# A change to a kernel

A Trainium2 kernel in raw Bass. Each change is traced through the code before it is run; then its result is given, and at the end why.

## The inputs

The reference program's inputs, by name, type and shape:

~~~text
x: float32 [6250, 128]
src: int32 [106250]
dst: int32 [106250]
edge_attr_64: float32 [106250, 64]
L0_gnn_W1: float32 [3, 128, 256]
L0_gnn_b1: float32 [3, 256]
L0_gnn_gamma: float32 [3, 256]
L0_gnn_beta: float32 [3, 256]
L0_gnn_W2: float32 [3, 256, 128]
L0_gnn_b2: float32 [3, 128]
L1_gnn_nw0: float32 [64, 128]
L1_gnn_ew0: float32 [64, 64]
L1_gnn_fnw0: float32 [128, 128]
L1_gnn_fnb0: float32 [128]
L1_gnn_few0: float32 [128, 128]
L1_gnn_feb0: float32 [128]
L1_gnn_g0: float32 [128]
L1_gnn_b0: float32 [128]
L1_gnn_nw1: float32 [64, 128]
L1_gnn_ew1: float32 [64, 128]
L1_gnn_fnw1: float32 [128, 128]
L1_gnn_fnb1: float32 [128]
L1_gnn_few1: float32 [128, 128]
L1_gnn_feb1: float32 [128]
L1_gnn_g1: float32 [128]
L1_gnn_b1: float32 [128]
L1_gnn_nw2: float32 [64, 128]
L1_gnn_ew2: float32 [64, 128]
L1_gnn_fnw2: float32 [128, 128]
L1_gnn_fnb2: float32 [128]
L1_gnn_few2: float32 [128, 128]
L1_gnn_feb2: float32 [128]
L1_gnn_g2: float32 [128]
L1_gnn_b2: float32 [128]
~~~

## The kernel

This version passes the check below. Parts that the changes do not touch are left out, as marked.

~~~python
from contextlib import ExitStack
import concourse.bass as bass
from concourse import mybir
F32, I32, BF16 = mybir.dt.float32, mybir.dt.int32, mybir.dt.bfloat16
ALU = mybir.AluOpType
ACT = mybir.ActivationFunctionType
AX = mybir.AxisListType.X
N, E, D, DE, HID, HALF = 6250, 106250, 128, 64, 256, 64
ROW = D + HALF
L = 3
P = 128
TILE = 125
SPLIT = TILE // 16 * 16
CH = 250
NCH = N // CH
J = 4
GE = P * J
NG = -(-E // GE)
LAST = E - (NG - 1) * GE
W = P // 3
WW = 2 * W
# ... lines 22 to 24 left out
NPAIR, SLOTS = NG // 2, RING // 2
# ... lines 26 to 33 left out
MATS = ["nw0", "few1", "fnw0", "fnw1", "fnw2", "nw2", "nw1", "ew0", "ew1", "ew2", "few0_e0", "few0_e1", "few0_h"]
class At:
    def __init__(self, base, off):
        self.base, self.off = base, off
    def __sub__(self, lag):
        return At(self.base, self.off - lag)
    def inside(self, n):
        return self.base is not None or 0 <= self.off < n
    def times(self, m, c=0):
        return self.off * m + c if self.base is None else self.base * m + (self.off * m + c)
def pipeline(e, n, unroll, peel, tail, body):
    end = peel + (n - peel - 1) // unroll * unroll
    for i in range(peel):
        body(At(None, i))
    with e.Fori(peel, end, unroll) as base:
        base = e.bass.s_assert_within(base, peel, end - unroll,
                                      skip_runtime_bounds_check_because="the loop counts by its step")
        for u in range(unroll):
            body(At(base, u))
    for i in range(end, n + tail):
        body(At(None, i))
def wait(e, sem, i, m=1, c=None):
    v = i.times(m, m if c is None else c)
    if not isinstance(v, int) or v > 0:
        e.wait_ge(sem, v)
def gnn_kernel(nc, a, out):
    with ExitStack() as ctx:
# ... lines 61 to 66 left out
        x_mid = dram("x_mid", [N, D])
# ... lines 68 to 77 left out
        mid_rows = xT_all[0:TILE, :].rearrange("p (t d) -> p t d", d=D)
        mats = sb("mats", [P, len(MATS) * P])
        lin = {n: mats[:, k * P:(k + 1) * P] for k, n in enumerate(MATS)}
        nw1_pair, ew0_pair, ew1_pair, ew2_pair, few0_h = (lin[n] for n in ("nw1", "ew0", "ew1", "ew2", "few0_h"))
        few0_e = [lin["few0_e0"], lin["few0_e1"]]
        Z0 = sb("Z0", [P, NP])
        Z1, Z2 = acc[:, 0, :], acc[:, 1, :]
        ring = sb("ring", [P, RING, J, 320])
# ... lines 86 to 128 left out
        ps = [ctx.enter_context(nc.psum_tensor(f"ps{i}", [P, 512], F32)) for i in range(8)]
        def cols(i):
            return bass.ds(i.times(CH), CH) if not isinstance(i.times(CH), int) else slice(i.off * CH, (i.off + 1) * CH)
        def rows_of(t, i):
            v = t.rearrange("(c p k) d -> c p k d", p=TILE, k=2)
            return v[i.off, :, :, :] if i.base is None else v[bass.ds(i.times(1), 1), :, :, :].rearrange("o p k d -> (o p) k d")
        def by_node(v):
# ... lines 136 to 145 left out
        def by_sixteens(e, to, of, done, rows=TILE):
            split = rows // 16 * 16
            e.dma_start(to[0:split], of[0:split]).then_inc(done, 16)
            e.dma_start(to[split:rows], of[split:rows]).then_inc(done, 16)
        def begin(e, S):
            e.sem_inc(S("issued"), 1)
# ... lines 152 to 242 left out
        def row_stats(e, S, rows, i, t=None):
# ... lines 244 to 285 left out
        def setup_phase():
            TILES = 2 * NCH
            PART = TILES // 5
            STEP = 4
            STEPS = -(-TILES // STEP)
            FIRST = 6
            hrow = [work[0:TILE, b, 0:STEP * D].rearrange("p (k d) -> p k d", k=STEP) for b in range(4)]
# ... lines 293 to 418 left out
        def bias(l, k):
            return vecs[:, 4 * l + k:4 * l + k + 1]
# ... lines 421 to 445 left out
        def turn_rows(bank, rows, width=P):
# ... lines 447 to 450 left out
        def few0_of(e, bank, t, e0T):
            to = bank[:, :].rearrange("p (h t a q) -> p t h a q", h=2, t=2, a=2)[:, t, :, :, :]
            return e.matmul(to, few0_e[t][:, :], e0T.rearrange("p (h a) q -> p h a q", a=2), start=True, stop=True)
        def edges_general(attr, term):
# ... lines 455 to 469 left out
            def sums(e, S, g):
# ... lines 471 to 520 left out
        def edge_layers_general():
            X, A, T = work[:, 0, :], work[:, 1, :], work[:, 2, :]
# ... lines 523 to 554 left out
            def by_edge(bank, c0):
                return lambda e, S, g: e.activation(own[:, :, c0:c0 + HALF], bank[:, :].rearrange("p (j c) -> p j c", j=J)[:, :, 0:HALF], ACT.Relu)
            def sums(e, S, g):
# ... lines 558 to 560 left out
                def add(c, d):
# ... lines 562 to 585 left out
        def first_indices(e, S):
            for g in range(RING):
                e.activation(idx_ring[:, g, :], src_idx[:, g, :], ACT.Copy).then_inc(S("idx"), 1)
        def next_indices(e, S, i):
            if i.base is not None or i.off + RING < NG:
                e.activation(idx_ring[:, i.off % RING, :].rearrange("p (o j) -> p o j", o=1),
                             src_idx[:, bass.ds(i.times(1, RING), 1), :], ACT.Copy).then_inc(S("idx"), 1)
        def make_onehot(e, i, onehot):
            g = bass.ds(i.times(1), 1)
            to = rel[:, g, :].rearrange("p o j -> p (o j)").rearrange("p (j o) -> p j o", o=1).broadcast_to([P, J, W])
            at = iota_w[:, 0:W].rearrange("p (o w) -> p o w", o=1).broadcast_to([P, J, W])
            return e.tensor_tensor(onehot[:, i.off % RING, :, 0:W], to, at, ALU.is_equal)
        def window_start(e, i):
            return e.value_load(starts[0:1, bass.ds(i.times(1), 1)], min_val=0, max_val=N - 1)
        def edges_phase(layer):
# ... lines 601 to 611 left out
            sums = [flat[:, at + b * 4 * WW:at + (b + 1) * 4 * WW].rearrange("p (k w) -> p k w", k=2) for b in range(SLOTS)]
            by_node = [work[0:WW, 4 + b, 0:wide] for b in range(2)]
# ... lines 614 to 629 left out
            def summed(e, S, k):
                if k.base is not None or k.off >= 0:
                    wait(e, S("sums"), k)
# ... lines 633 to 664 left out
            def act(e, S):
                e.activation(idx_ring[:, :, :], src_idx[:, 0:RING, :], ACT.Copy).then_inc(S("idx"), SLOTS)
                e.activation(acc[:, 0, 0:N], xT, ACT.Copy).then_inc(S("kept"), 1)
# ... lines 668 to 670 left out
                def copy_sums(k):
                    wait(e, S("sums"), k)
                    wait(e, S("turned"), k - 2)
                    e.activation(by_node[k.off % 2], ps[k.off % 2][0:WW, 0:wide], ACT.Copy).then_inc(S("by_node"), 1)
                def step(i):
                    if i.base is None and i.off == LASTPAIR:
                        copy_sums(i - 1)
                    if i.inside(NPAIR):
                        b = i.off % SLOTS
                        parts = halves(i)
                        for h, (lo, hi) in enumerate(parts):
# ... lines 682 to 684 left out
                            e.activation(pair_rows[:, b, lo:hi, D:2 * D], pair_rows[:, b, lo:hi, 0:D], ACT.Exp,
                                         bias=negc[:, :]).then_inc(S("exp"), 2 // len(parts))
                        if i.base is not None or i.off + SLOTS < NPAIR:
                            e.activation(idx_ring[:, 2 * b:2 * b + 2, :], src_idx[:, bass.ds(i.times(2, RING), 2), :],
                                         ACT.Copy).then_inc(S("idx"), 1)
                    if term and (i - 2).inside(NPAIR):
                        k = i - 2
                        for g in range(2):
# ... lines 693 to 695 left out
                            e.activation(term_out[k.off % 2][:, g, :], ps[4 + g][:, :], ACT.Copy).then_inc(S("term"), 1)
# ... lines 697 to 705 left out
            def pe(e, S):
                def step(i):
# ... lines 708 to 720 left out
                    if (i - 1).inside(NPAIR):
# ... lines 722 to 724 left out
                        parts = halves(k)
                        wait(e, S("acc" if term else "by_node"), k - 2)
# ... lines 727 to 729 left out
                        for h, (lo, hi) in enumerate(parts):
                            wait(e, S("mexp"), k, 2, h + 1 if len(parts) == 2 else 2)
# ... lines 732 to 734 left out
                        ins.then_inc(S("sums"), 1)
# ... lines 736 to 743 left out
                    for k in [i - 2, i - 1] if i.base is None and i.off == LASTPAIR else [i - 2]:
                        if not k.inside(NPAIR) or i.base is None and i.off == NPAIR:
                            continue
                        wait(e, S("by_node"), k)
                        wait(e, S("agg0" if attr else "acc"), k - 2)
                        to, rows = turned(k)[0], by_node[k.off % 2]
# ... lines 750 to 765 left out
            def dve(e, S):
# ... lines 767 to 771 left out
                def onehot_of(i):
                    summed(e, S, i - SLOTS)
                    to = rel[:, pair_of(i), :].rearrange("p g j -> p (g j)").rearrange("p (j o) -> p j o", o=1).broadcast_to([P, 2 * J, WW])
                    at = columns.rearrange("p (o w) -> p o w", o=1).broadcast_to([P, 2 * J, WW])
                    e.tensor_tensor(hot[i.off % SLOTS], to, at, ALU.is_equal).then_inc(S("onehot"), 1)
# ... lines 777 to 786 left out
                def add_up(k):
# ... lines 788 to 794 left out
                    if attr:
                        wait(e, S("agg0"), k - 1)
                        to = Z0[0:HALF, bass.ds(w, WW)]
                        e.tensor_tensor(to, to, turned(k)[0][2][0:HALF], ALU.add).then_inc(S("agg0"), 1)
                    wait(e, S("acc"), k)
                    e.reciprocal(aggr[b], sums[b][:, 0, 0:WW]).then_inc(S("over"), 1)
                def divide(k):
                    b = k.off % SLOTS
                    wait(e, S("over"), k)
                    e.tensor_tensor(aggr[b], aggr[b], sums[b][:, 1, 0:WW], ALU.mult).then_inc(S("quot"), 1)
                    if k.base is None and k.off == 0:
                        e.wait_ge(S("kept"), 1)
                def place(k):
# ... lines 808 to 810 left out
                    e.tensor_tensor(acc[:, 0, bass.ds(w, WW)], aggr[k.off % SLOTS], xT_all[:, bass.ds(w, WW)],
                                    ALU.add).then_inc(S("node"), 1)
                def step(i):
# ... lines 814 to 823 left out
                    if i.inside(NPAIR):
                        b = i.off % SLOTS
                        parts = halves(i)
                        for h, (lo, hi) in enumerate(parts):
                            wait(e, S("exp"), i, 2, h + 1 if len(parts) == 2 else 2)
                            m = pair_rows[:, b, lo:hi, 0:D]
                            e.scalar_tensor_tensor(out=m, in0=m, scalar=EPS_MSG, in1=pair_rows[:, b, lo:hi, D:2 * D], op0=ALU.add,
                                                   op1=ALU.mult).then_inc(S("mexp"), 2 // len(parts))
# ... lines 832 to 865 left out
        def nodes_phase(last, whole):
# ... lines 867 to 873 left out
            hrow = [ring[0:TILE, b, 0, 0:2 * D].rearrange("p (k d) -> p k d", k=2) for b in range(4)]
            b2_cols, b2_rows = (spare[:, 3, k * P:k * P + n] for k, n in ((0, TILE), (1, D)))
            def tiles_of(i):
                return slice(2 * i.off, 2 * i.off + 2) if i.base is None else bass.ds(i.times(2), 2)
            def pool(e, S):
                if last:
                    for i in range(NCH):
# ... lines 881 to 885 left out
                        e.tensor_tensor(mid_rows[:, tiles_of(k), :], mid_rows[:, tiles_of(k), :], hrow[i % 4],
                                        ALU.add).then_inc(S("rows"), 1)
# ... lines 888 to 893 left out
            def dve(e, S):
# ... lines 895 to 922 left out
                def last_rows(i):
                    if i.inside(NCH):
                        wait(e, S("W2"), i)
                        wait(e, S("rows"), i - 4)
                        e.tensor_tensor(to_add[i.off % 4], ps[i.off % 4][0:TILE, 0:2 * D].rearrange("p (k d) -> p k d", k=2),
                                        b2_rows[0:TILE, :].rearrange("p (o d) -> p o d", o=1).broadcast_to([TILE, 2, D]),
                                        ALU.add).then_inc(S("with_b2"), 1)
                    if (i - 1).inside(NCH):
                        k = i - 1
                        wait(e, S("with_b2"), k)
                        e.tensor_scalar(hrow[k.off % 4], to_add[k.off % 4], 0.0, None, ALU.max).then_inc(S("x_new"), 1)
                    if (i - 3).inside(NCH):
                        k = i - 3
                        wait(e, S("rows"), k)
                        for t in range(2):
                            row_stats(e, S, mid_rows, k, t).then_inc(S("row_stats"), 1)
                def out_rows(i):
                    if i.inside(NCH):
# ... lines 941 to 945 left out
                        e.tensor_scalar(b, ps[i.off % 4][:, 0:CH], b2[:, :], 0.0, ALU.add, ALU.max).then_inc(S("x_new"), 1)
                    if (i - 2).inside(NCH):
# ... lines 948 to 950 left out
                        e.tensor_copy(hrow[k.off % 4], ps[4 + k.off % 4][0:TILE, 0:2 * D].rearrange("p (k d) -> p k d", k=2)
                                      ).then_inc(S("rows"), 1)
# ... lines 953 to 963 left out
            def act(e, S):
                for n, (at, width) in enumerate(left):
                    e.wait_ge(S("W1"), n + 1)
                    for h in range(2):
                        ins = e.activation(hid[:, h, at:at + width], ps[n % 5][:, h * 256:h * 256 + width], ACT.Identity,
                                           bias=b1[:, h:h + 1])
# ... lines 970 to 973 left out
                def out_rows(i):
                    if i.inside(NCH):
                        wait(e, S("W2"), i - 4)
                        for h in range(2):
                            ins = e.activation(hr[i.off % 4][:, h, :], hid[:, h, cols(i)], ACT.Relu,
                                               bias=sh[:, h:h + 1], scale=sc[:, h:h + 1])
                        ins.then_inc(S("hr"), 1)
                pipeline(e, NCH, 4, 4, 0, out_rows)
                if not last:
                    for i in SHARED:
                        e.wait_ge(S("rows"), i + 1)
                        by_sixteens(e, rows_of(msg_table, At(None, i)), hrow[i % 4], S(TABLE[i % 4]))
            def pe(e, S):
# ... lines 987 to 996 left out
                def last_rows(i):
                    wait(e, S("hr"), i)
                    wait(e, S("with_b2"), i - 4)
                    for t in range(2):
                        for h in range(2):
                            ins = e.matmul(ps[i.off % 4][0:TILE, t * D:(t + 1) * D], hr[i.off % 4][:, h, t:CH:2], W2[:, h, :],
                                           start=(h == 0), stop=(h == 1))
                    ins.then_inc(S("W2"), 1)
                def out_rows(i):
                    if i.inside(NCH):
                        wait(e, S("hr"), i)
                        wait(e, S("x_new"), i - 4)
                        for h in range(2):
                            ins = e.matmul(ps[i.off % 4][:, 0:CH], W2[:, h, :], hr[i.off % 4][:, h, :],
                                           start=(h == 0), stop=(h == 1))
                        ins.then_inc(S("W2"), 1)
                    if (i - 1).inside(NCH):
                        k = i - 1
                        wait(e, S("x_new"), k)
                        wait(e, S("rows"), k - 4)
                        for t in range(2):
                            ins = e.transpose(ps[4 + k.off % 4][0:TILE, t * D:(t + 1) * D],
                                              xc[k.off % 4][:, t:CH:2], ident[:, :])
                        ins.then_inc(S("turn"), 1)
                if last:
                    pipeline(e, NCH, 4, 8, 0, last_rows)
                    return
                pipeline(e, NCH, 4, 8, 1, out_rows)
                shift_pe(e, S)
            def sync(e, S):
                if last:
                    for k in range(5):
# ... lines 1029 to 1039 stand in the diff
                        return
                    wait(e, S("rows"), i)
                    begin(e, S)
                    by_sixteens(e, rows_of(msg_table, i), hrow[i.off % 4], S(TABLE[i.off % 4]))
                for i in range(NCH):
                    step(At(None, i))
                stores(e, S, TABLE, NCH)
            names = "W1 hid issued x_in0 x_in1 x_in2 x_in3 x_in4 b2_cols b2_rows b2_kept with_b2 row_stats x_new x_kept stats scale var root norm W2 turn cmax hr rows".split() + TABLE + SHIFT
# ... lines 1048 to 1052 left out
        def hidden_phase():
            nrow = [ring[0:TILE, 4 + b, 2, 0:2 * D].rearrange("p (k d) -> p k d", k=2) for b in range(4)]
            hrow = [ring[0:TILE, 4 + b, 0:2, 0:ROW] for b in range(4)]
            xc = [work[:, 0, b * 256:b * 256 + CH] for b in range(2)]
            x1 = [work[:, 1 + b // 2, b % 2 * 256:b % 2 * 256 + CH] for b in range(4)]
            kept_parts = onehot[0:TILE, :, :, :].rearrange("p s j w -> p (s j w)")
            parts = [kept_parts[:, b * 3 * ROW:(b + 1) * 3 * ROW].bitcast(BF16).rearrange("p (k q d) -> p k q d", k=2, q=3) for b in range(4)]
            rest = [spare[0:TILE, b, 0:2 * ROW].rearrange("p (k d) -> p k d", k=2) for b in range(2)]
            zero = spare[0:W, 2, 0:3 * ROW // 2].bitcast(BF16)
            def pe(e, S):
                def step(i):
# ... lines 1064 to 1071 left out
                    if (i - 2).inside(NCH):
# ... lines 1073 to 1075 left out
                        e.matmul(ps[2 + k.off % 2][:, 0:CH], lin["nw0"][:, :], xc[k.off % 2], start=True, stop=True).then_inc(S("nw0"), 1)
                    if (i - 3).inside(NCH):
                        k = i - 3
                        wait(e, S("h0"), k)
                        wait(e, S("x1"), k - 1)
                        e.matmul(ps[4][:, 0:CH], lin["fnw0"][:, :], Z0[:, cols(k)], start=True, stop=True).then_inc(S("fnw0"), 1)
                    if (i - 5).inside(NCH):
                        k = i - 5
                        wait(e, S("x1"), k)
                        wait(e, S("h1"), k - 1)
                        e.matmul(ps[5][:, 0:CH], nw1_pair[:, :], x1[k.off % 4], start=True, stop=True).then_inc(S("nw1"), 1)
                        wait(e, S("h1_rows"), k - 2)
                        for t in range(2):
                            nodes = slice(k.times(CH, t), k.times(CH, CH), 2)
                            to = ps[6 + k.off % 2][0:TILE, t * ROW:(t + 1) * ROW]
                            e.matmul(to[:, 0:D], Z0[:, nodes], few0_h[:, :], start=True, stop=True)
                            ins = e.matmul(to[:, D:ROW], x1[k.off % 4][:, t:CH:2], nw1_pair[:, 0:HALF],
                                           start=True, stop=True)
                        ins.then_inc(S("by_node"), 1)
                for i in range(NCH + 5):
                    step(At(None, i))
            def act(e, S):
                row_roots(e, S)
                def step(i):
# ... lines 1100 to 1112 stand in the diff
                        e.activation(ps[4][:, 256:256 + CH], ps[4][:, 0:CH], ACT.Relu, bias=bias(0, 0)).then_inc(S("y"), 1)
                    if (i - 5).inside(NCH):
# ... lines 1115 to 1127 stand in the diff
                        wait(e, S("nw0"), k - 2)
                        e.tensor_copy(in_order(xc[k.off % 2]), by_node(ps[k.off % 2][:, 0:CH])).then_inc(S("xc"), 1)
                    if (i - 2).inside(NCH):
# ... lines 1131 to 1141 stand in the diff
                        wait(e, S("by_node"), k)
                        wait(e, S(TABLE[b]), k, 8, -8 * b)
# ... lines 1144 to 1155 stand in the diff
                    begin(e, S)
                    e.memset(Z1[0:HALF, cols(i)], 0.0).then_inc(S("z"), 1)
                    e.memset(Z2[:, cols(i)], 0.0).then_inc(S("z"), 1)
                    wait(e, S("rest"), i)
                    wait(e, S(f"lasting_parts{b}"), i, 8, -8 * b)
                    begin(e, S)
                    e.tensor_copy(parts[b][:, :, 1, :], rest[b % 2]).then_inc(S("mid"), 1)
                    wait(e, S("mid"), i)
                    begin(e, S)
                    e.tensor_tensor(parts[b][:, :, 2, :], rest[b % 2], parts[b][:, :, 1, :], ALU.subtract).then_inc(S("low"), 1)
                for i in range(NCH):
                    step(At(None, i))
                e.memset(Z1[0:HALF, N:NP], 0.0).then_inc(S("z"), 1)
                e.memset(Z2[:, N:NP], 0.0).then_inc(S("z"), 1)
                e.wait_ge(S("z"), 2 * NCH + 2)
            def sync(e, S):
                e.wait_ge(S("zero"), 1)
                e.dma_start(h_parts[N:N + W, :, :].rearrange("r k d -> r (k d)"), zero).then_inc(S("zeros"), 16)
                def step(i):
                    if i.inside(NCH):
                        wait(e, S("h1_rows"), i)
                        begin(e, S)
                        by_sixteens(e, rows_of(h_table, i), hrow[i.off % 4], S(TABLE[i.off % 4]))
                    if (i - 1).inside(NCH):
                        k = i - 1
                        b = k.off % 4
                        wait(e, S("low"), k)
                        begin(e, S)
                        by_sixteens(e, rows_of(h_parts[0:N, :, :].rearrange("r q d -> r (q d)"), k),
# ... lines 1185 to 1191 stand in the diff
        def parts_stored(e, S):
            stores(e, S, [f"lasting_parts{b}" for b in range(4)], NCH)
        def edge_layers_phase():
            X1 = [xT_all[:, s * GE:(s + 1) * GE] for s in range(RING)]
            A, X2, C = ([work[:, 2 * n + b, :] for b in range(2)] for n in range(3))
            rows = ring[:, :, :, 0:ROW]
            left = xT_all[:, RING * GE:(RING + 1) * GE].rearrange("p (j c) -> p j c", j=J)
            parts = [[xT_all[:, (RING + 1) * GE + (3 * b + q) * GE // 2:(RING + 1) * GE + (3 * b + q + 1) * GE // 2]
                      .bitcast(BF16).rearrange("p (j c) -> p j c", j=J) for q in range(3)] for b in range(2)]
# ... lines 1201 to 1206 stand in the diff
                t = t - at
                c = t - BEHIND
                return c if t.off % RING == 0 and (t.base is not None or 0 <= c.off < NHC * RING) else None
            def part(c):
                return slice(c.times(31), c.times(31) + HC) if c.base is None else bass.ds(c.times(31), HC)
            def nodes_of(t, c):
                return t[part(c), :].rearrange("(p k) d -> p (k d)", k=2)
            def sync(e, S):
                def step(i):
                    if i.inside(NG):
                        s = i.off % RING
                        wait(e, S("turn2"), i - RING)
                        begin(e, S)
                        wait(e, S("one_hotT"), i - 4)
                        begin(e, S)
                        if i.base is None and i.off == 0:
                            parts_stored(e, S)
                        at = bass.ds(i.times(1), 1)
                        src = rel_rows[at, :, :].rearrange("o j p -> o (j p)").broadcast_to([3 * W, GE])
                        e.dma_start(relb[:, i.off % 4, :], src).then_inc(S(f"rel{i.off % 4}"), 16)
                        w = e.value_load(starts[0:1, at], min_val=0, max_val=N - 1)
                        for q in range(3):
                            e.dma_start(window[q * W:(q + 1) * W, s, :], h_parts[bass.ds(w, W), q, :]).then_inc(S(f"window{s}"), 16)
                        e.dma_start(X1[s], e0_few[at, :, :].rearrange("o p q -> (o p) q")).then_inc(S(f"term{s}"), 16)
                    c = chunk(i, 18)
                    if c is not None:
                        wait(e, S("out"), c, 1, RING)
                        begin(e, S)
                        by_sixteens(e, nodes_of(out, c), xm, S("stored"), HALVES)
                    c = chunk(i, 11)
                    if c is not None:
                        wait(e, S("stored"), c, 4, 0)
                        begin(e, S)
                        by_sixteens(e, xm, nodes_of(x_mid, c), S("mid_in"), HALVES)
                pipeline(e, NG, RING, 5 * RING, 11, step)
                e.wait_ge(S("stored"), 32 * NHC)
            def pool(e, S):
                def step(i):
                    wait(e, S("turn2"), i - RING)
                    gathers(e, S, i, h_table, rows, TAG)
                pipeline(e, NG, RING, RING, 0, step)
# ... lines 1248 to 1254 left out
            def pe(e, S):
                def step(i):
                    if i.inside(NG):
                        s = i.off % RING
                        gathered(e, S, i, TAG)
                        wait(e, S(f"window{s}"), i, 6, 48 - 6 * s)
                        wait(e, S("one_hotT"), i)
                        wait(e, S("X1"), i - 1)
                        turn(e, S, i, ps[0], 0, P, 0).then_inc(S("turn1"), 1)
# ... lines 1264 to 1272 stand in the diff
                        k = i - 2
                        wait(e, S("e1"), k)
                        wait(e, S("X2"), k - 1)
                        turn(e, S, k, ps[3], D, HALF, D).then_inc(S("turn2"), 1)
# ... lines 1277 to 1284 stand in the diff
                        wait(e, S("e2"), k - 1)
                        for j in range(J):
                            ins = e.matmul(ps[6][:, j * P:(j + 1) * P], C[k.off % 2][:, j * P:(j + 1) * P], ew2_pair[:, :],
                                           start=True, stop=True)
                        ins.then_inc(S("ew2"), 1)
                    if (i - 7).inside(NG):
                        k = i - 7
                        s = k.off % RING
                        wait(e, S("low"), k)
                        wait(e, S("agg"), k - 1, 2)
                        wait(e, S("onehot"), k)
                        for j in range(J):
                            for q in range(3):
                                ins = e.matmul(ps[7][:, 0:W], parts[k.off % 2][q][:, j, :], onehot_b[:, s, j, 0:W],
                                               start=(j == q == 0), stop=(j == J - 1 and q == 2))
                        ins.then_inc(S("sums"), 1)
                    c = chunk(i, 3)
                    if c is not None:
                        wait(e, S("agg"), c, 2, 2 * DONE + 2)
                        wait(e, S("out"), c, 1, 0)
                        e.matmul(ps[4][:, 0:HC], lin["fnw1"][:, :], Z1[:, part(c)], start=True, stop=True).then_inc(S("fnw1"), RING)
                    c = chunk(i, 5)
                    if c is not None:
                        wait(e, S("x2"), c, 1, RING)
                        e.matmul(ps[4][0:HALF, 0:HC], lin["nw2"][:, 0:HALF], y, start=True, stop=True).then_inc(S("nw2"), RING)
                    c = chunk(i, 7)
                    if c is not None:
                        wait(e, S("h2"), c, 1, RING)
                        e.matmul(ps[4][:, 0:HC], lin["fnw2"][:, :], Z2[:, part(c)], start=True, stop=True).then_inc(S("fnw2"), RING)
# ... lines 1314 to 1319 left out
                pipeline(e, NG, RING, 4 * RING, 7, step)
            def act(e, S):
                first_indices(e, S)
                def by_edge(k, bank, c0, name):
                    return e.activation(ring[:, k.off % RING, :, c0:c0 + HALF],
                                        bank[:, :].rearrange("p (j c) -> p j c", j=J)[:, :, 0:HALF], ACT.Relu).then_inc(S(name), 1)
                def step(i):
                    if i.inside(NG):
                        gathered(e, S, i, TAG)
                        next_indices(e, S, i)
                        wait(e, S("X1"), i)
                        wait(e, S("ew1"), i - 2)
# ... lines 1332 to 1338 stand in the diff
                        e.activation(parts[k.off % 2][1], left, ACT.Copy).then_inc(S("mid"), 1)
                    if (i - 5).inside(NG):
                        k = i - 5
                        wait(e, S("e2"), k)
                        wait(e, S("sums"), k - 2)
                        e.activation(parts[k.off % 2][0], ring[:, k.off % RING, :, ROW:ROW + D], ACT.Copy).then_inc(S("high"), 1)
                    if (i - 3).inside(NG):
# ... lines 1346 to 1352 stand in the diff
                    c = chunk(i, 4)
                    if c is not None:
                        wait(e, S("fnw1"), c, 1, RING)
                        e.activation(y, ps[4][:, 0:HC], ACT.Relu, bias=bias(1, 0)).then_inc(S("y"), RING)
                    c = chunk(i, 6)
                    if c is not None:
                        wait(e, S("nw2"), c, 1, RING)
                        e.activation(Z2[0:HALF, part(c)], ps[4][0:HALF, 0:HC], ACT.Relu).then_inc(S("h2"), RING)
                    c = chunk(i, 8)
                    if c is not None:
                        wait(e, S("fnw2"), c, 1, RING)
                        e.activation(z, ps[4][:, 0:HC], ACT.Relu, bias=bias(2, 0)).then_inc(S("z"), RING)
                pipeline(e, NG, RING, 4 * RING, 6, step)
            def dve(e, S):
                def hots(i):
                    wait(e, S(f"rel{i.off % 4}"), i, 4, 16 - 4 * (i.off % 4))
                    wait(e, S("turn2"), i - 4)
                    e.tensor_scalar(onehotT[:, i.off % 4, :], relb[:, i.off % 4, :], iota_p[0:3 * W, :], None,
                                    ALU.is_equal).then_inc(S("one_hotT"), 1)
                def step(i):
                    if i.base is None and i.off == 0:
# ... lines 1374 to 1379 stand in the diff
                        wait(e, S(f"term{s}"), i, 2, 16 - 2 * s)
                        e.tensor_tensor(X1[s], X1[s], ps[0][:, :], ALU.add).then_inc(S("X1"), 1)
                    if (i - 2).inside(NG):
                        k = i - 2
                        wait(e, S("turn2"), k)
                        wait(e, S("few1"), k - 2)
                        e.tensor_copy(X2[k.off % 2], ps[3][:, :]).then_inc(S("X2"), 1)
                    c = chunk(i, 5)
                    if c is not None:
                        wait(e, S("y"), c, 1, RING)
                        e.tensor_scalar(y, y, bias(1, 2), bias(1, 3), ALU.mult, ALU.add).then_inc(S("x2"), RING)
                    c = chunk(i, 9)
                    if c is not None:
                        wait(e, S("z"), c, 1, RING)
                        e.tensor_scalar(z, z, bias(2, 2), bias(2, 3), ALU.mult, ALU.add).then_inc(S("x3"), RING)
                    c = chunk(i, 10)
                    if c is not None:
# ... lines 1397 to 1410 stand in the diff
                        make_onehot(e, k, onehot_b).then_inc(S("onehot"), 1)
                    if (i - 6).inside(NG):
                        k = i - 6
                        wait(e, S("mid"), k)
                        e.tensor_tensor(parts[k.off % 2][2], left, parts[k.off % 2][1], ALU.subtract).then_inc(S("low"), 1)
                    if (i - 5).inside(NG):
                        k = i - 5
                        wait(e, S("high"), k)
                        wait(e, S("low"), k - 1)
                        e.tensor_tensor(left, ring[:, k.off % RING, :, ROW:ROW + D], parts[k.off % 2][0],
                                        ALU.subtract).then_inc(S("left"), 1)
                pipeline(e, NG, RING, 4 * RING, 8, step)
            names = ["issued", "idx", "high", "left", "mid", "low", "sums", "one_hotT", "onehot", "X1", "X2", "turn1", "turn2", "few1", "A", "C",
                     "ew1", "ew2", "e1", "e2", "agg", "fnw1", "nw2", "fnw2", "turn3", "y", "h2", "z", "x2", "x3", "out", "mid_in", "stored"] + [f"{n}{s}" for n in ("window", "term") for s in range(RING)] + \
# ... lines 1425 to 1432 left out
        def output_phase(whole):
# ... lines 1434 to 1440 left out
            def pe(e, S):
                def step(i):
                    if i < len(left):
# ... lines 1444 to 1446 left out
                        e.matmul(ps[i % 2][:, 0:width], lin["fnw1"][:, :], Z1[:, at:at + width], start=True, stop=True).then_inc(S("fnw1"), 1)
                    if 0 <= i - 1 < len(left):
# ... lines 1449 to 1453 left out
                        e.matmul(ps[2 + k % 2][0:HALF, 0:width], lin["nw2"][:, 0:HALF], y[k % 2][:, 0:width], start=True,
                                 stop=True).then_inc(S("nw2"), 1)
                    if 0 <= i - 2 < len(left):
# ... lines 1457 to 1461 left out
                        e.matmul(ps[4 + k % 2][:, 0:width], lin["fnw2"][:, :], Z2[:, at:at + width], start=True, stop=True).then_inc(S("fnw2"), 1)
# ... lines 1463 to 1473 left out
            def act(e, S):
                def step(i):
                    if i < len(left):
# ... lines 1477 to 1480 left out
                        e.activation(y[i % 2][:, 0:width], ps[i % 2][:, 0:width], ACT.Relu, bias=bias(1, 0)).then_inc(S("y"), 1)
                    if 0 <= i - 1 < len(left):
# ... lines 1483 to 1485 left out
                        e.activation(Z2[0:HALF, at:at + width], ps[2 + k % 2][0:HALF, 0:width], ACT.Relu).then_inc(S("h2"), 1)
                    if 0 <= i - 2 < len(left):
# ... lines 1488 to 1492 left out
                        e.activation(z[k % 2][:, 0:width], ps[4 + k % 2][:, 0:width], ACT.Relu, bias=bias(2, 0)).then_inc(S("z"), 1)
                for i in range(len(left) + 2):
                    step(i)
            def dve(e, S):
                def step(i):
                    if i < len(left):
# ... lines 1499 to 1501 left out
                        e.tensor_scalar(t, t, bias(1, 2), bias(1, 3), ALU.mult, ALU.add).then_inc(S("x2"), 1)
                    if 0 <= i - 2 < len(left):
# ... lines 1504 to 1506 left out
                        e.tensor_scalar(t, t, bias(2, 2), bias(2, 3), ALU.mult, ALU.add).then_inc(S("x3"), 1)
                    if 0 <= i - 3 < len(left):
                        k = i - 3
                        rows = left[k][1] // 2
                        e.wait_ge(S("turn"), k + 1)
                        e.wait_ge(S(f"mid{k % 3}"), 32 * (k // 3 + 1))
                        e.tensor_tensor(xm[k % 3][0:rows, :], xm[k % 3][0:rows, :], ps[6 + k % 2][0:rows, 0:2 * D], ALU.add).then_inc(S("out"), 1)
# ... lines 1514 to 1541 left out
            def S(name):
                if name.startswith(("gather", "lasting")):
                    if name not in gather_sems:
                        gather_sems[name] = sem(name)
                    return gather_sems[name]
                return shared[turn][used.index(name)]
# ... lines 1548 to 1638 left out
~~~

## The check

Each version is built for the chip and then run in the instruction-level simulator with its race detector on. The run must end, and the outputs must be finite and agree with the reference within bounds. A version can fail by a data race, a semaphore race, a deadlock, NaN or inf, wrong values, a read of memory that it has not written, or a refusal by the build. The simulator fills memory that was never written with NaN and refuses most reads of bytes that still belong to an earlier tile.

## Change 1, to the kernel above

~~~diff
--- before.py
+++ after.py
@@ -1029,11 +1029,12 @@
                         at = slice(10 * k, 10 * (k + 1))
                         by_sixteens(e, mid_rows[:, at, :], a["x"][:, 10 * k * D:10 * (k + 1) * D].rearrange("p (t d) -> p t d", d=D),
                                     S(f"x_in{k}"))
-                    def keep(i):
-                        wait(e, S("rows"), i)
-                        begin(e, S)
-                        by_sixteens(e, rows_of(x_mid, i), mid_rows[:, tiles_of(i), :], S("lasting_mid"))
-                    pipeline(e, NCH, 4, 4, 0, keep)
+                    kept = x_mid.rearrange("(c p k) d -> p c (k d)", p=TILE, k=2)
+                    rows = mid_rows.rearrange("p (c k) d -> p c (k d)", k=2)
+                    for c in range(0, NCH, 2):
+                        to = min(c + 2, NCH)
+                        e.wait_ge(S("rows"), to)
+                        by_sixteens(e, kept[:, c:to, :], rows[:, c:to, :], S("lasting_mid"))
                     return
                 def step(i):
                     if i.base is None and i.off in SHARED:
@@ -1100,13 +1101,6 @@
                     if i.inside(NCH):
                         wait(e, S("n_turn"), i - 4)
                         normalized(e, mid_rows, i, nrow[i.off % 4]).then_inc(S("n"), 1)
-                    if (i - 6).inside(NCH):
-                        k = i - 6
-                        b = k.off % 4
-                        wait(e, S("few_rows"), k)
-                        wait(e, S("h1_rows"), k)
-                        wait(e, S(f"lasting_parts{b}"), k, 8, -8 * b)
-                        e.activation(parts[b][:, :, 0, :], hrow[b], ACT.Copy).then_inc(S("high"), 1)
                     if (i - 3).inside(NCH):
                         k = i - 3
                         wait(e, S("fnw0"), k)
@@ -1115,13 +1109,25 @@
                         k = i - 5
                         wait(e, S("nw1"), k)
                         e.activation(Z1[HALF:P, cols(k)], ps[5][HALF:P, 0:CH], ACT.Relu).then_inc(S("h1"), 1)
-                pipeline(e, NCH, 4, 12, 6, step)
+                    if (i - 7).inside(NCH):
+                        k = i - 7
+                        b = k.off % 4
+                        wait(e, S("few_rows"), k)
+                        wait(e, S("h1_rows"), k)
+                        wait(e, S(f"lasting_parts{b}"), k, 8, -8 * b)
+                        e.activation(parts[b][:, :, 0, :], hrow[b], ACT.Copy).then_inc(S("high"), 1)
+                pipeline(e, NCH, 4, 12, 7, step)
             def dve(e, S):
                 e.memset(zero, 0.0).then_inc(S("zero"), 1)
                 e.tensor_tensor(odd_rel, odd_rel, steps_of_pairs, ALU.subtract).then_inc(S("by_group"), 1)
                 row_scales(e, S)
                 e.wait_ge(S("by_group"), 1)
                 def step(i):
+                    if (i - 4).inside(NCH):
+                        k = i - 4
+                        wait(e, S("y"), k)
+                        wait(e, S("by_node"), k - 4)
+                        e.tensor_scalar(x1[k.off % 4], ps[4][:, 256:256 + CH], bias(0, 2), bias(0, 3), ALU.mult, ALU.add).then_inc(S("x1"), 1)
                     if (i - 1).inside(NCH):
                         k = i - 1
                         wait(e, S("n_turn"), k)
@@ -1131,11 +1137,6 @@
                         k = i - 2
                         wait(e, S("nw0"), k)
                         e.tensor_scalar(Z0[HALF:P, cols(k)], ps[2 + k.off % 2][HALF:P, 0:CH], 0.0, None, ALU.max).then_inc(S("h0"), 1)
-                    if (i - 4).inside(NCH):
-                        k = i - 4
-                        wait(e, S("y"), k)
-                        wait(e, S("by_node"), k - 4)
-                        e.tensor_scalar(x1[k.off % 4], ps[4][:, 256:256 + CH], bias(0, 2), bias(0, 3), ALU.mult, ALU.add).then_inc(S("x1"), 1)
                     if (i - 6).inside(NCH):
                         k = i - 6
                         b = k.off % 4
@@ -1144,12 +1145,12 @@
                         new = ps[6 + k.off % 2][0:TILE, 0:2 * ROW].rearrange("p (k d) -> p k d", k=2)
                         e.tensor_copy(hrow[b][:, :, 0:D], new[:, :, 0:D]).then_inc(S("few_rows"), 1)
                         e.tensor_scalar(hrow[b][:, :, D:ROW], new[:, :, D:ROW], 0.0, None, ALU.max).then_inc(S("h1_rows"), 1)
-                    if (i - 7).inside(NCH):
-                        k = i - 7
+                    if (i - 8).inside(NCH):
+                        k = i - 8
                         wait(e, S("high"), k)
                         wait(e, S("low"), k - 2)
                         e.tensor_tensor(rest[k.off % 2], hrow[k.off % 4], parts[k.off % 4][:, :, 0, :], ALU.subtract).then_inc(S("rest"), 1)
-                pipeline(e, NCH, 4, 12, 7, step)
+                pipeline(e, NCH, 4, 12, 8, step)
             def pool(e, S):
                 def step(i):
                     b = i.off % 4
@@ -1185,7 +1186,7 @@
                                     parts[b].rearrange("p k q d -> p k (q d)"), S(f"lasting_parts{b}"))
                 pipeline(e, NCH, 4, 8, 1, step)
                 stores(e, S, TABLE, NCH)
-                e.wait_ge(S("lasting_mid"), 32 * NCH)
+                e.wait_ge(S("lasting_mid"), 32 * (NCH // 2 + 1))
                 e.wait_ge(S("zeros"), 16)
             names = "issued by_group var root scale norm n n_turn xc nw0 fnw0 nw1 by_node h0 y h1 x1 few_rows h1_rows high rest mid low zero zeros z".split() + TABLE
             return ("hidden", names, dict(sync=sync, pool=pool, act=act, pe=pe, dve=dve))
@@ -1201,6 +1202,8 @@
             onehot_b = onehot[:, :, :, :].rearrange("p s j w -> p (s j w)").bitcast(BF16).rearrange("p (s j w) -> p s j w", s=RING, j=J)
             TAG = "h"
             y, z = params[:, 0:HC], params[:, 256:256 + HC]
+            def few1_of(k):
+                return ps[5 if k.off % 2 else 2]
             HALVES = HC // 2
             xm = stat[0:HALVES, :, :].rearrange("p h c -> p (h c)")[:, 0:2 * D]
             def chunk(t, at):
@@ -1264,9 +1267,9 @@
                     if (i - 1).inside(NG):
                         k = i - 1
                         wait(e, S("A"), k)
-                        wait(e, S("e1"), k - 2)
+                        wait(e, S("e1"), k - 1)
                         for j in range(J):
-                            ins = e.matmul(ps[1 + k.off % 2][:, j * P:(j + 1) * P], A[k.off % 2][:, j * P:(j + 1) * P], ew1_pair[:, :],
+                            ins = e.matmul(ps[1][:, j * P:(j + 1) * P], A[k.off % 2][:, j * P:(j + 1) * P], ew1_pair[:, :],
                                            start=True, stop=True)
                         ins.then_inc(S("ew1"), 1)
                     if (i - 2).inside(NG):
@@ -1277,8 +1280,8 @@
                     if (i - 3).inside(NG):
                         k = i - 3
                         wait(e, S("X2"), k)
-                        wait(e, S("C"), k - 1)
-                        e.matmul(ps[5][:, :], lin["few1"][:, :], X2[k.off % 2], start=True, stop=True).then_inc(S("few1"), 1)
+                        wait(e, S("C"), k - 2)
+                        e.matmul(few1_of(k)[:, :], lin["few1"][:, :], X2[k.off % 2], start=True, stop=True).then_inc(S("few1"), 1)
                     if (i - 4).inside(NG):
                         k = i - 4
                         wait(e, S("C"), k)
@@ -1332,7 +1335,7 @@
                         e.activation(A[i.off % 2], X1[i.off % RING], ACT.Relu, bias=bias(0, 1)).then_inc(S("A"), 1)
                     if (i - 1).inside(NG):
                         wait(e, S("ew1"), i - 1)
-                        by_edge(i - 1, ps[1 + (i.off - 1) % 2], ROW, "e1")
+                        by_edge(i - 1, ps[1], ROW, "e1")
                     if (i - 6).inside(NG):
                         k = i - 6
                         wait(e, S("left"), k)
@@ -1346,7 +1349,7 @@
                         k = i - 3
                         wait(e, S("few1"), k)
                         wait(e, S("ew2"), k - 2)
-                        e.activation(C[k.off % 2], ps[5][:, :], ACT.Relu, bias=bias(1, 1)).then_inc(S("C"), 1)
+                        e.activation(C[k.off % 2], few1_of(k)[:, :], ACT.Relu, bias=bias(1, 1)).then_inc(S("C"), 1)
                     if (i - 4).inside(NG):
                         wait(e, S("ew2"), i - 4)
                         by_edge(i - 4, ps[6], ROW + HALF, "e2")
@@ -1374,6 +1377,14 @@
                         hots(i)
                     if (i - -1).inside(NG):
                         hots(i - -1)
+                    if (i - 8).inside(NG):
+                        k = i - 8
+                        w = window_start(e, k)
+                        wait(e, S("sums"), k)
+                        wait(e, S("agg"), k - 1, 2)
+                        for half, Z in ((slice(0, HALF), Z1), (slice(HALF, P), Z2)):
+                            place = Z[half, bass.ds(w, W)]
+                            e.tensor_tensor(place, place, ps[7][half, 0:W], ALU.add).then_inc(S("agg"), 1)
                     if i.inside(NG):
                         s = i.off % RING
                         wait(e, S("turn1"), i)
@@ -1397,14 +1408,6 @@
                         wait(e, S("turn3"), c, 1, RING)
                         wait(e, S("mid_in"), c, 4, 32)
                         e.tensor_tensor(xm, xm, ps[4][0:HALVES, 0:2 * D], ALU.add).then_inc(S("out"), RING)
-                    if (i - 8).inside(NG):
-                        k = i - 8
-                        w = window_start(e, k)
-                        wait(e, S("sums"), k)
-                        wait(e, S("agg"), k - 1, 2)
-                        for half, Z in ((slice(0, HALF), Z1), (slice(HALF, P), Z2)):
-                            place = Z[half, bass.ds(w, W)]
-                            e.tensor_tensor(place, place, ps[7][half, 0:W], ALU.add).then_inc(S("agg"), 1)
                     if (i - 4).inside(NG):
                         k = i - 4
                         wait(e, S("sums"), k - RING)
~~~

### Trace

1. The diff, in order.
- nodes_phase `sync`, `last` branch: the looped `keep` becomes unrolled stores of two chunks each from `mid_rows` to `x_mid`, on `lasting_mid`. One `begin` goes.
- hidden `act`: the `high` block moves from lag 6 to lag 7, placed last; tail is 7.
- hidden `dve`: `x1` (lag 4) moves first; `rest` moves from lag 7 to lag 8; tail is 8.
- hidden `sync`: the `lasting_mid` total changes.
- edge_layers: `few1_of` picks `ps[5]` for odd groups and `ps[2]` for even ones; `ew1` uses `ps[1]` only; the waits on `e1` and `C` change.
- edge_layers `dve`: the `agg` block (lag 8, `ps[7]`, Z1, Z2) moves ahead of `X1`.

2. Stores of `x_mid`. `NCH = 6250 // 250 = 25`. The loop runs c = 0, 2, ..., 24, which is 13 trips; `to` is 2, 4, ..., 24, 25. Pool increments `rows` once per chunk after adding into `mid_rows[:, tiles_of(k), :]`, so `e.wait_ge(S("rows"), to)` covers chunks c to to-1. The last trip waits for 25. Each `by_sixteens` makes two DMAs of 16, so 13 * 32 = 416, and the hidden phase waits for `32 * (NCH // 2 + 1)` = 32 * 13 = 416. The totals agree.

3. Shapes of those stores. `"(c p k) d -> p c (k d)"` gives DRAM [125, 25, 256]. Row 250c + 2p + k is the same row that `rows_of` names. On SBUF, tiles 2c and 2c+1 merge to 256 contiguous elements. Both sides slice to [112, 2, 256] and [13, 2, 256], or one chunk at c = 24; partitions stay in dim 0. The rearrange needs an even tile count; the five loads of ten tiles address 50. The width of `xT_all` is left out, but it must hold those 50.

4. Does the missing `begin` remove an ordering? It only increments `issued`, and no printed line waits on `issued`. The `SHARED` stores in `act` have the bare form `e.wait_ge(S("rows"), i + 1)` then `by_sixteens`, and the issuing sequencer performs the wait before dispatch. Several DMAs share `lasting_mid`; the Trainium skill's DMA page warns that intermediate counts then tell nothing, yet the printed wait is only for the full total. Closed.

5. Hidden trip counts. `pipeline(25, 4, 12, tail)` has end = 12 + 12 // 4 * 4 = 24. In `act` the tail covers i = 24..31; k = i - 7 reaches 24 at i = 31. In `dve` it covers i = 24..32; k = i - 8 reaches 24 at i = 32. In the loop, i runs 12..23, so k is 5..16 and 4..15, all inside. Base 12 is a multiple of 4, so `k.off % 4` names the right buffer: i = 12 gives off -7, slot 1, and k = 5 has slot 1.

6. Can `hrow[b]` be overwritten too soon with the longer lag? `hrow` of k is written at dve step k+6. `rest` of k-4 reads the same slot at dve step k+4, earlier on the same in-order queue. That `rest` waited on `high` of k-4, so ACT's read is done too. The table store of k-4 is covered by `wait(e, S(TABLE[b]), k, 8, -8 * b)`: k = 5, b = 1 gives 32. At k = 4..7 two steps of slack remain.

7. `parts` and `rest`. `high` of k waits `lasting_parts{b}` at 8k - 8b, 32 for k = 4, and that store follows `low`, which follows `rest`. `rest[k % 2]` waits `low` of k-2, after Pool's reads of that buffer. Both hold at any lag.

8. Is there a new cycle in the hidden phase? At step i, PE's `fnw0` of i-3 waits `x1` of i-4, now first in dve step i. Before it stands dve step i-1, whose last wait is `high` of i-9, from act step i-2. That act step needs PE no later than step i-2 and `h1_rows` of i-9, from dve step i-3. Dve step i then needs `y` of i-4 (act i-1), `nw0` of i-2 (PE i, issued before `fnw0`), `by_node` of i-6 (PE i-1) and `high` of i-8 (act i-1). Act step i needs `fnw0` and `nw1` of PE i, and dve i-1 for `high`. No edge returns to a later point.

9. Sync in the same phase at step i waits `low` of i-1, which needs `rest` of i-1 at dve step i+7. Before that point dve writes `hrow` of i+1, which needs the table store of i-3, issued at sync step i-3. Act's `high` of i-1 needs the parts store of i-5, issued at sync step i-4. No deadlock here.

10. `ps[4]` in the hidden phase: `fnw0` of k waits `x1` of k-1, ACT's `y` waits `fnw0`, and `x1` waits `y`. PE, ACT and DVE thus take the bank in turn, and the move of `x1` changes no wait.

11. `ew1` on one bank. PE at step k+1 writes `ps[1]` after `wait(e, S("e1"), k - 1)`; ACT's `e1` of k-1 is the only printed reader of that bank. k = 0 makes the wait value 0, skipped; k = 1 waits 1; k = 207 waits 207. ACT issues `e1` of k-1 at act step k, needing `X1` and `A` of group k, which PE step k has fed through `turn1`. `A[i % 2]` still waits `ew1` of i-2. No cycle.

12. `few1` on two banks. k = 0 writes `ps[2]`, k = 1 `ps[5]`, and k = 2 `ps[2]` after `C` reaches 1, meaning group 0 was read. `C` reads `few1_of(k)` after `few1` of k. RING is even by `NPAIR, SLOTS = NG // 2, RING // 2` and the pairing of slots, and the loop steps by RING from 4 * RING, so parity of `k.off` is parity of k. Does `ew1` still touch `ps[2]`? No: both its matmul and `by_edge(i - 1, ps[1], ...)` name `ps[1]`. The other printed users are `ps[0]`, `ps[3]`, `ps[4]`, `ps[6]` and `ps[7]`. Lines 1314 to 1319 are left out; they presumably hold `turn3`, whose consumer reads `ps[4]`.

13. Does the weaker `C` wait lose protection of another buffer? `X2[k % 2]` is rewritten after `few1` of k-2. `C[k % 2]` is rewritten after `ew2` of k-2, and `ew2` waits `C` of k. Each buffer keeps its own wait.

14. `agg` moved before `X1`. Dve step i needs `sums` of i-8, from PE step i-1. That PE step needs `one_hotT` of i-1 (dve i-2), `X1` of i-2, `X2` of i-4, `low` of i-8 (dve i-2), `onehot` of i-8 (dve i-4) and `agg` of i-9 (dve i-1). `C` of i-5 and `e2` of i-6 come from act step i-2. Nothing needs dve step i. PE's chunk waits at step i-2 reach dve's `x2` of step i-2; `fnw1` waits for an `agg` that now issues earlier within its step.

15. Data around the move. `ps[7]` is guarded by `wait(e, S("agg"), k - 1, 2)` on PE and `sums` on DVE. The read-modify-write of overlapping windows keeps its own `agg` wait at 2k. `fnw1` reads Z1 only after the same `agg` count; ACT's `h2` writes Z2 partitions 0..63 while `agg` writes 64..127. `BEHIND` and `DONE` are left out, but neither their values nor the groups' step indices change. The tail of 8 still reaches k = 207.

16. Operands are legal as printed: matmuls write one bank, DVE takes at most one PSUM input, and DMAs touch SBUF and DRAM. No fault stands. The riskiest new access is the even-group `few1` write into `ps[2]`, closed by `wait(e, S("C"), k - 2)`; the single `ps[1]` is closed by the `e1` wait at k-1. The forecast is a pass, with the unseen lines as the remaining risk.

Verdict before the run: it passes the check (chance of passing: 90 in 100).

### Result

The version failed with a data race.

~~~text
RaceCondition: Single-core race (core 0)
WRITE(ring) without proper synchronization with prior op READ(ring) which is DVE instruction #2927, but this WRITE is only synchronized with DVE instructions through #2926.
Prior Instruction I-23024 : DVE TensorTensor wait:S[phase1_sem22]>=18 out=[dt.float32@spare_set+512:[[2048, 125], [1, 384]]] in=[dt.float32@ring_set+8960:[[10240, 125], [320, 2], [1, 192]], dt.bfloat16@onehot_set+3456:[[8192, 125], [576, 2], [1, 192]]] op=AluOpType.subtract  update:S[phase1_sem20]++1
Current Instruction I-23037 : DVE TensorCopy wait:S[phase1_sem29]>=160 out=[dt.float32@ring_set+8960:[[10240, 125], [320, 2], [1, 128]]] in=[dt.float32@ps7_set:[[512, 125], [192, 2], [1, 128]]]  update:S[phase1_sem17]++1
~~~

## Trying a fix

`TABLE[3]` at 160 makes the current write the `few_rows` copy of k = 23, in dve step 29. The prior read, #2927, waits `low` at 18, so it is `rest` of 19, in step 27. Queue order alone does not order them. Before the change `rest` of 19 stood in step 26, ahead of `h1_rows` of 21 in step 27, which `by_node` of 23 waits for through PE. At lag 8 `rest` follows that instruction, likely #2926. `rest` of 20, in step 28, waits `high` of 20 and `low` of 18. In the loop the wait for `nw0` of k+4 brings in `xc` of dve step k+5 and hides this; the tail has no such group for k = 23 and 24. The copy must wait for `rest` of k-4; that one wait also covers the `h1_rows` write and keeps the new lag.

~~~diff
--- before.py
+++ after.py
@@ -1144,4 +1144,5 @@
                         wait(e, S(TABLE[b]), k, 8, -8 * b)
                         new = ps[6 + k.off % 2][0:TILE, 0:2 * ROW].rearrange("p (k d) -> p k d", k=2)
+                        wait(e, S("rest"), k - 4)
                         e.tensor_copy(hrow[b][:, :, 0:D], new[:, :, 0:D]).then_inc(S("few_rows"), 1)
                         e.tensor_scalar(hrow[b][:, :, D:ROW], new[:, :, D:ROW], 0.0, None, ALU.max).then_inc(S("h1_rows"), 1)
~~~

For k = 23 the new wait is `rest` at 20, reached exactly by `rest` of 19, issued two steps earlier, so it cannot deadlock. `rest` of 20 may already have counted, but its increment follows on the same queue, as in the printed `with_b2` wait. For k below 4 the value is not positive and the wait is skipped. The remaining risk is a second fault in the edge layers, where `agg` moved and the banks changed; their printed buffers have waits of their own. Chance of passing: 87 in 100.

The patched version passed the check.

The pass confirms that waiting for `rest` of k-4 closes the reported race and that no second fault fails this check; the patched version was not run on a chip. It cures the fault, keeps lag 8, and makes Vector wait where another path already gave the order. "the wait for `nw0` of k+4 brings in `xc`" leans on PE lines 1073 to 1075, which are left out: likely, not shown.

## Why change 1 failed

The rule comes from the message: an overwrite on Vector needs a semaphore path from Vector's own earlier read, or an explicit drain between them. Before the change `low` of k-4 gave a second one, through `rest` of k-2. On a chip harm is unlikely: four Vector instructions lie between, the queue is strict FIFO, and the Trainium skill's VectorE page reports that one intervening operation removed a stale read-after-write, which is a different hazard.

The trace in hindsight. Step 6 went wrong. It asked the right question about `hrow` and closed it with "earlier on the same in-order queue", taking issue order for completion. ACT's read through `high` and the table store were covered, but DVE's own read was not, and two steps of slack are not a semaphore.

The printed code showed it. Asking which wait implies that `rest` of k-4 is finished gives `low` of k-4 at lag 7 but only `low` of k-5 at lag 8. Another printed path runs through `x1` of k+2, `y`, `fnw0` and `x1` of k+1. It had to be followed into the tail, where `if (i - 4).inside(NCH)` ends at step 28. It still serves k = 21 and 22. Chunk 24 lacks it as well: its `by_node` waits `h1_rows` of 22, issued before `rest` of 20, and step 29's `rest` of 21 waits `low` of 19.

Step 5 counted those tail trips only for slots and ranges. Step 8 calls `high` of i-9 the last wait of dve step i-1, but `wait(e, S("low"), k - 2)` follows it, there `low` of i-11; Pool makes that from `rest` of i-11, issued at dve step i-3, so it adds no cycle. Step 12's "presumably" rests on omitted lines and settles nothing. Step 16's "No fault stands" falls with step 6.

To carry over. When a read is moved to a later pipeline step, find the semaphore path from it to the next overwrite of its slot, same engine included, and repeat the search in the tail, where other stages have stopped issuing the waits that carried that path.
